# A change to a kernel

A Trainium2 kernel in Tile for eight cores. Each change is traced through the code before it is run; then its result is given, and at the end why.

## The inputs

From the reference program:

~~~python
kernel_name = 'mk_seq_preln_d1_jaxref_r4_6e9f82'
~~~

The reference program's inputs, by name, type and shape, before any split over the cores:

~~~text
L0_attn_u: bfloat16 [4, 2048, 256]
L0_attn_W_in: bfloat16 [1024, 256]
L0_attn_b_in: bfloat16 [1024]
L0_attn_W_x: bfloat16 [48, 512]
L0_attn_b_x: bfloat16 [48]
L0_attn_W_dt: bfloat16 [512, 16]
L0_attn_b_dt: bfloat16 [512]
L0_attn_A_log: bfloat16 [512, 16]
L0_attn_D: bfloat16 [512]
L0_attn_W_out: bfloat16 [256, 512]
L0_attn_b_out: bfloat16 [256]
L0_ffn_Wg: bfloat16 [4, 256]
L0_ffn_bg: bfloat16 [4]
L0_ffn_Wi: bfloat16 [1024, 256]
L0_ffn_Wo: bfloat16 [256, 1024]
L0_ffn_A: bfloat16 [4, 4, 256]
L0_ffn_B: bfloat16 [4, 1024, 4]
~~~

## The kernel

This version passes the check below.

~~~python
import concourse.bass as bass
import concourse.tile as tile
from concourse import mybir
F32 = mybir.dt.float32
BF = mybir.dt.bfloat16
U32 = mybir.dt.uint32
ALU = mybir.AluOpType
ACT = mybir.ActivationFunctionType
ENG = mybir.EngineType
ALL8 = [list(range(8))]
T = 2048
SIZES = [256, 512, 512, 512, 256]
STARTS = [sum(SIZES[:i]) for i in range(len(SIZES))]
NCH = len(SIZES)
MAXC = 512
LOOK = 4
RECV_BASE = [64, 0, 64, 0, 96]
RECV_TILE = [1, 0, 0, 1, 1]
def input_shard_spec():
    return {
        "L0_attn_W_dt": ("hbm", None),
        "L0_attn_b_dt": ("hbm",),
        "L0_attn_A_log": ("hbm", None),
        "L0_attn_D": ("hbm",),
        "L0_attn_W_out": (None, "hbm"),
    }
def kernel(tc, ins, outs):
    nc = tc.nc
    out = outs[0]
    u = ins["L0_attn_u"]
    W_in = ins["L0_attn_W_in"]
    b_in = ins["L0_attn_b_in"]
    pid = nc.sync.snap(nc.sync.partition_id())
    bat = nc.sync.snap(pid // 2)
    half = nc.sync.snap(pid % 2)
    from contextlib import ExitStack
    with ExitStack() as es:
        C = es.enter_context(tc.tile_pool(name="const", bufs=1))
        W = es.enter_context(tc.tile_pool(name="work", bufs=2))
        P = es.enter_context(tc.tile_pool(name="psum", bufs=1, space=bass.MemoryType.PSUM))
        DR = es.enter_context(tc.tile_pool(name="dram", bufs=1, space=bass.MemoryType.DRAM))
        def misc(dtype=F32):
            n = 512 if dtype == F32 else 1024
            return P.tile([128, n], dtype, name="misc", tag="misc", bufs=3)
        u_sb = C.tile([128, 16, 256], BF, name="u_sb")
        win_x = W.tile([128, 4, 256], BF, name="win_x", tag="psend", bufs=1)
        wx_nat = W.tile([48, 512], BF, name="wx_nat", tag="xn", bufs=1)
        winh = W.tile([128, 2, 2, 256], BF, name="winh", tag="x1", bufs=2)
        wdt_nat = C.tile([128, 2, 16], BF, name="wdt_nat")
        binx_b = C.tile([128, 4], BF, name="binx_b")
        binh_b = C.tile([128, 2, 2], BF, name="binh_b")
        bx_row = C.tile([1, 3, 32], BF, name="bx_row")
        vec_b = C.tile([128, 2, 2], BF, name="vec_b")
        alog_b = C.tile([128, 2, 16], BF, name="alog_b")
        wout_nat = W.tile([128, 2, 256], BF, name="wout_nat", tag="xnT", bufs=2)
        ident = C.tile([128, 128], BF, name="ident")
        ones1 = C.tile([1, 128], BF, name="ones1")
        mhalf = C.tile([128, 16], F32, name="mhalf")
        iota16 = C.tile([128, 4, 4], F32, name="iota16")
        wi_nat = W.tile([128, 8, 256], BF, name="wi_nat", tag="hs", bufs=2)
        wo_nat = W.tile([128, 2, 1024], BF, name="wo_nat", tag="hs", bufs=2)
        bm_nat = C.tile([128, 8, 4, 4], BF, name="bm_nat")
        ag_nat = C.tile([128, 256], BF, name="ag_nat")
        bg_row = C.tile([1, 24], BF, name="bg_row")
        bo_row = C.tile([1, 256], BF, name="bo_row")
        ures = C.tile([128, 8, 256], BF, name="ures")
        unT = C.tile([128, 2, T], BF, name="unT")
        dt = C.tile([128, 2, T], F32, name="dt")
        sz = C.tile([128, 2, T], BF, name="sz")
        A_sb = C.tile([128, 2, 16], F32, name="A_sb")
        vec = C.tile([128, 2, 2], F32, name="vec")
        binh = C.tile([128, 2, 2], F32, name="binh")
        bdbc = C.tile([96, 1], F32, name="bdbc")
        dD = C.tile([128, 2, 128], BF, name="dD")
        mv = C.tile([128, 16, 2], F32, name="mv")
        rstd = C.tile([128, 16], F32, name="rstd")
        wxT = C.tile([128, 4, 96], BF, name="wxT")
        wf = C.tile([128, 2, 96], BF, name="wf")
        winT = C.tile([128, 2, 2, 2, 128], BF, name="winT")
        wdtT = C.tile([16, 2, 128], BF, name="wdtT")
        woutT = C.tile([128, 2, 256], BF, name="woutT")
        wiT = C.tile([128, 8, 2, 128], BF, name="wiT")
        woT = C.tile([128, 8, 256], BF, name="woT")
        bmT = C.tile([128, 1024], BF, name="bmT")
        agT = C.tile([128, 2, 24], BF, name="agT")
        laTs = [C.tile([128, 2, 256], BF, name=f"laT{i}") for i in range(2)]
        la = [C.tile([128, 2, 128], BF, name=f"la{i}") for i in range(2)]
        cdram = [DR.tile([16, SIZES[c]], BF, name=f"cdram{c}") for c in range(NCH)]
        ddram = DR.tile([128, 4, 16, 128], BF, name="ddram")
        recvt = [C.tile([128, 8, 256], BF, name=f"recvt{i}") for i in range(2)]
        recv = [recvt[RECV_TILE[c]][RECV_BASE[c]:RECV_BASE[c] + SIZES[c] // 8] for c in range(NCH)]
        every = [nc.dram_tensor(f"every{c}", [SIZES[c] // 256, 8, 8, 16, 256], BF) for c in range(NCH)]
        cc = es.enter_context(tc.collective(
            replica_groups=ALL8, sems=2 * NCH,
            shared_outs=[r[:] for r in recvt] + [e[:, :, :, :, :] for e in every]))
        sems = cc.sems
        ub = u[bass.ds(bat, 1), :, :].rearrange("o (j p) k -> p (o j) k", p=128)
        def blocks(c):
            return range(STARTS[c] // 128, (STARTS[c] + SIZES[c]) // 128)
        def cols(c):
            return slice(STARTS[c], STARTS[c] + SIZES[c])
        def load_u(c):
            b = blocks(c)
            nc.sync.dma_start(out=u_sb[:, b.start:b.stop, :], in_=ub[:, b.start:b.stop, :])
        def load_ures(c):
            j0 = STARTS[c] // 256
            nt = SIZES[c] // 128
            m = 16 * nt
            src = u[:, cols(c), :].rearrange("b (t r i) k -> r b t i k", r=8, i=16)
            for b in range(4):
                j, v = divmod(b * m, 128)
                nc.sync.dma_start(out=ures[v:v + m, j0 + j, :],
                                  in_=src[bass.ds(pid, 1), b].rearrange("o t i k -> (o t) i k"))
        xs = {}
        dtxT = {}
        dtx = {}
        Bt = {}
        dbc = {}
        done_sp = set()
        done_dtxT = set()
        Cb = {}
        Dg = {}
        def ln_stats(c, bl):
            sts = []
            for j in bl:
                sts.append(W.tile([128, 6], F32, name="st", bufs=4))
                nc.vector.bn_stats(out=sts[-1][:], in_=u_sb[:, j, :])
            for st, j in zip(sts, bl):
                nc.vector.bn_aggr(out=mv[:, j, :], in_=st[:])
            ve = W.tile([128, 4], F32, name="ve", bufs=2)
            n = len(bl)
            nc.vector.tensor_scalar(out=ve[:, 0:n], in0=mv[:, bl.start:bl.stop, 1], scalar1=1e-5, scalar2=None,
                                    op0=ALU.add)
            nc.gpsimd.tensor_tensor(out=rstd[:, bl.start:bl.stop], in0=ve[:, 0:n], in1=mhalf[:, 0:n], op=ALU.pow)
        nbias = C.tile([128, 16], F32, name="nbias")
        uns = {}
        def ln_norm(c, bl):
            b0 = blocks(c).start
            if bl.start == b0:
                uns[c] = W.tile([128, 4, 256], BF, name="un", bufs=1)
            nc.vector.scalar_tensor_tensor(out=nbias[:, bl.start:bl.stop], in0=mv[:, bl.start:bl.stop, 0], scalar=-1.0,
                                           in1=rstd[:, bl.start:bl.stop], op0=ALU.mult, op1=ALU.mult)
            for j in bl:
                if c == 0:
                    nc.vector.tensor_scalar(out=uns[c][:, j - b0, :], in0=u_sb[:, j, :], scalar1=rstd[:, j:j + 1],
                                            scalar2=nbias[:, j:j + 1], op0=ALU.mult, op1=ALU.add)
                else:
                    nc.scalar.activation(uns[c][:, j - b0, :], u_sb[:, j, :], ACT.Identity, scale=rstd[:, j:j + 1],
                                         bias=nbias[:, j:j + 1])
        def ln_T(c):
            n = len(blocks(c))
            un = uns[c]
            ps = misc(BF)
            v = ps[:, 0:n * 256].rearrange("p (b t) -> p b t", b=2)
            for i in range(n):
                for kb in range(2):
                    nc.tensor.transpose(v[:, kb, i * 128:(i + 1) * 128], un[:, i, kb * 128:(kb + 1) * 128], ident[:])
            nc.scalar.copy(out=unT[:, :, cols(c)], in_=v)
        def do_dbc(c):
            n = SIZES[c]
            ps = misc()
            for kb in range(2):
                nc.tensor.matmul(ps[0:96, 0:n], lhsT=wf[:, kb, :], rhs=unT[:, kb, cols(c)],
                                 start=kb == 0, stop=kb == 1)
            d = W.tile([96, MAXC], BF, name="dbc", bufs=4)
            dbc[c] = d
            nc.scalar.activation(d[:, 0:n], ps[0:96, 0:n], ACT.Identity, bias=bdbc[:])
            nc.sync.dma_start(out=cdram[c][:], in_=d[64:80, 0:n])
        def do_bt(c):
            nb = SIZES[c] // 128
            ps = misc(BF)
            v = ps[:, 0:nb * 16].rearrange("p (b n) -> p b n", b=nb)
            for j in range(nb):
                nc.tensor.transpose(v[:, j, :], dbc[c][32:48, j * 128:(j + 1) * 128], ident[32:48, 32:48])
            def copy():
                t_ = W.tile([128, 4, 16], BF, name="Bt", bufs=1)
                Bt[c] = t_
                nc.vector.tensor_copy(out=t_[:, 0:nb], in_=v)
            return copy
        def softplus(c, q):
            done_sp.add((c, q))
            n = SIZES[c]
            ps = misc()
            nc.tensor.matmul(ps[:, 0:n], lhsT=wdtT[:, q, :], rhs=dbc[c][0:16, 0:n], start=True, stop=True)
            nc.scalar.activation(dt[:, q, cols(c)], ps[:, 0:n], ACT.Softplus, bias=vec[:, 0, q:q + 1])
        def silu(c, q):
            n = SIZES[c]
            ps = misc()
            for kb in range(2):
                nc.tensor.matmul(ps[:, 0:n], lhsT=winT[:, 1, q, kb, :], rhs=unT[:, kb, cols(c)],
                                 start=kb == 0, stop=kb == 1)
            nc.scalar.activation(sz[:, q, cols(c)], ps[:, 0:n], ACT.Silu, bias=binh[:, 1, q:q + 1])
        def do_x(c, q):
            n = SIZES[c]
            if q == 0:
                xs[c] = W.tile([128, 2, MAXC], BF, name="xs", bufs=2)
            ps = misc()
            for kb in range(2):
                nc.tensor.matmul(ps[:, 0:n], lhsT=winT[:, 0, q, kb, :], rhs=unT[:, kb, cols(c)],
                                 start=kb == 0, stop=kb == 1)
            nc.scalar.activation(xs[c][:, q, 0:n], ps[:, 0:n], ACT.Identity, bias=binh[:, 0, q:q + 1])
        def do_dtx(c, q):
            n = SIZES[c]
            nb = n // 128
            if q == 0:
                dtx[c] = W.tile([128, 2, MAXC], BF, name="dtx", bufs=1)
                dtxT[c] = W.tile([128, 2, 4, 128], BF, name="dtxT", bufs=2)
            eng = nc.vector if c == 0 else nc.gpsimd
            eng.tensor_tensor(out=dtx[c][:, q, 0:n], in0=dt[:, q, cols(c)], in1=xs[c][:, q, 0:n], op=ALU.mult)
        def do_dtxT(c, q):
            done_dtxT.add((c, q))
            nb = SIZES[c] // 128
            ps = misc(BF)
            v = ps[:, 0:nb * 128].rearrange("p (b t) -> p b t", b=nb)
            for j in range(nb):
                nc.tensor.transpose(v[:, j, :], dtx[c][:, q, j * 128:(j + 1) * 128], ident[:])
            nc.scalar.copy(out=dtxT[c][:, q, 0:nb], in_=v)
        def do_cb(c, g):
            n = SIZES[c]
            t_ = W.tile([128, 4, MAXC], BF, name="Cb", bufs=3)
            Cb[c, g] = t_
            src = cdram[c][4 * g:4 * g + 4, :].unsqueeze(0).to_broadcast([128, 4, n])
            nc.sync.dma_start(out=t_[:, :, 0:n], in_=src)
        def do_diag(c, g):
            nb = SIZES[c] // 128
            d = W.tile([128, 4, 4, 128], BF, name="Dg", bufs=3)
            Dg[c, g] = d
            nc.gpsimd.affine_select(
                out=d[:, 0:nb], in_=Bt[c][:, 0:nb, 4 * g:4 * g + 4].unsqueeze(3).to_broadcast([128, nb, 4, 128]),
                pattern=[[0, nb], [0, 4], [1, 128]], base=0, channel_multiplier=-1,
                compare_op=ALU.is_equal, fill=0.0)
        def scatter_diag(c):
            nb = SIZES[c] // 128
            full = ddram[:]
            for j in range(nb):
                dst = bass.AP(tensor=full.tensor, offset=full.offset + j * 2048, ap=[[128, 16], [8193, 128], [1, 1]])
                nc.sync.dma_start(out=dst, in_=dbc[c][32:48, j * 128:(j + 1) * 128].unsqueeze(2))
        def load_diag(c, g):
            nb = SIZES[c] // 128
            d = W.tile([128, 4, 4, 128], BF, name="Dg", bufs=3)
            Dg[c, g] = d
            nc.sync.dma_start(out=d[:, 0:nb], in_=ddram[:, 0:nb, 4 * g:4 * g + 4, :])
        def weights2(a):
            ps5 = misc(BF)
            v = ps5[:, 0:512].rearrange("p (q b m) -> p q b m", q=2, b=2)
            for q in range(2):
                for kb in range(2):
                    nc.tensor.transpose(v[:, q, kb, :], winh[:, a, q, kb * 128:(kb + 1) * 128], ident[:])
            nc.scalar.copy(out=winT[:, a], in_=v)
        def weights3():
            ps = misc(BF)
            v = ps[:, 0:512].rearrange("p (q b m) -> p q b m", q=2, b=2)
            for o in range(2):
                for q in range(2):
                    nc.tensor.transpose(v[:, q, o, :], wout_nat[:, o, q * 128:(q + 1) * 128], ident[:])
            nc.scalar.copy(out=woutT[:].rearrange("p q (o m) -> p q o m", o=2), in_=v)
        def weights4():
            for h in range(2):
                ps = misc(BF)
                v = ps[:].rearrange("p (f b m) -> p f b m", f=4, b=2)
                for f in range(4):
                    for kb in range(2):
                        nc.tensor.transpose(v[:, f, kb, :], wi_nat[:, 4 * h + f, kb * 128:(kb + 1) * 128], ident[:])
                nc.scalar.copy(out=wiT[:, 4 * h:4 * h + 4], in_=v)
                yield
            for h in range(2):
                ps = misc(BF)
                v = ps[:].rearrange("p (f o m) -> p f o m", f=4, o=2)
                for f in range(4):
                    for o in range(2):
                        fb = 4 * h + f
                        nc.tensor.transpose(v[:, f, o, :], wo_nat[:, o, fb * 128:(fb + 1) * 128], ident[:])
                nc.scalar.copy(out=woT[:, 4 * h:4 * h + 4].rearrange("p f (o m) -> p f o m", o=2), in_=v)
                yield
            ps = misc(BF)
            for f in range(8):
                nc.tensor.transpose(ps[0:16, f * 128:(f + 1) * 128],
                                    bm_nat[:, f].rearrange("p e r -> p (e r)"), ident[:])
            nc.scalar.copy(out=bmT[0:16, :], in_=ps[0:16, :])
            nc.sync.dma_start(out=bmT[64:80, :], in_=bmT[0:16, :])
            nc.sync.dma_start(out=bmT[96:112, :], in_=bmT[0:16, :])
            yield
            ps = misc(BF)
            v = ps[:, 0:256].rearrange("p (b m) -> p b m", b=2)
            for kb in range(2):
                nc.tensor.transpose(v[:, kb, :], ag_nat[:, kb * 128:(kb + 1) * 128], ident[:])
            nc.scalar.copy(out=agT[:], in_=v[:, :, 0:24])
            yield
        yz = {}
        def outproj(c):
            nt = SIZES[c] // 128
            ps_send = W.tile([128, 4, 256], BF, name="psend", tag="psend", bufs=1)
            for t2 in range(nt // 2):
                ps = misc()
                for k in range(2):
                    t = 2 * t2 + k
                    for q in range(2):
                        nc.tensor.matmul(ps[:, k * 256:(k + 1) * 256], lhsT=yz[c][:, q, t * 128:(t + 1) * 128],
                                         rhs=woutT[:, q, :], start=q == 0, stop=q == 1)
                nc.scalar.copy(out=ps_send[:, 2 * t2:2 * t2 + 2, :], in_=ps[:].rearrange("p (k d) -> p k d", k=2))
                yield 1.2 if t2 < nt // 2 - 1 else 1.8
            inc = cc.remote_dma_broadcast_einops(recv[c], ps_send[:, 0:nt, :], remote_sem=sems[2 * c],
                                                 rearrange="R (S p) t d -> S (t p) R d", sizes={"p": 16})
            cc.wait_inc(sems[2 * c], inc, acquire=[recv[c]])
            yield 6.0
        def ffn(c):
            J = SIZES[c] // 256
            N = J * 128
            m = SIZES[c] // 8
            b0 = RECV_BASE[c]
            rv = recvt[RECV_TILE[c]]
            j0 = STARTS[c] // 256
            vb = 4 // J
            def residual(px):
                nc.tensor.matmul(px[:, 0:J * 256], lhsT=ident[:],
                                 rhs=ures[:, j0:j0 + J].rearrange("p j k -> p (j k)"),
                                 start=True, stop=False, skip_group_check=True)
                for j in range(J):
                    nc.tensor.matmul(px[:, j * 256:(j + 1) * 256], lhsT=ones1[:], rhs=bo_row[:], start=False,
                                     stop=False, skip_group_check=True)
                for j in range(J):
                    for bp in range(vb):
                        o = px[m * bp:m * bp + m, j * 256:(j + 1) * 256]
                        for r in range(2):
                            nc.tensor.matmul(o, lhsT=ident[b0:b0 + m, b0:b0 + m],
                                             rhs=rv[b0:b0 + m, 2 * (vb * j + bp) + r, :],
                                             start=False, stop=r == 1, skip_group_check=True,
                                             **({} if J == 2 else {"tile_position": (b0, m * bp)}))
            px = misc()
            residual(px)
            x1 = W.tile([128, 2, 256], F32, name="x1", bufs=2)
            nc.scalar.copy(out=x1[:, 0:J].rearrange("p j k -> p (j k)"), in_=px[:, 0:J * 256])
            yield 2.4
            mv2 = W.tile([128, 2, 2], F32, name="mv2", bufs=2)
            sts = []
            for j in range(J):
                sts.append(W.tile([128, 6], F32, name="st", bufs=4))
                nc.vector.bn_stats(out=sts[-1][:], in_=x1[:, j, :])
            for j in range(J):
                nc.vector.bn_aggr(out=mv2[:, j, :], in_=sts[j][:])
            ve = W.tile([128, 2], F32, name="ve2", bufs=2)
            nc.vector.tensor_scalar(out=ve[:, 0:J], in0=mv2[:, 0:J, 1], scalar1=1e-5, scalar2=None, op0=ALU.add)
            rs = W.tile([128, 2], F32, name="rs2", bufs=2)
            nc.gpsimd.tensor_tensor(out=rs[:, 0:J], in0=ve[:, 0:J], in1=mhalf[:, 0:J], op=ALU.pow)
            yield 3.5
            xn = W.tile([128, 2, 256], BF, name="xn", bufs=1)
            nb2 = W.tile([128, 2], F32, name="nb2", bufs=2)
            nc.vector.scalar_tensor_tensor(out=nb2[:, 0:J], in0=mv2[:, 0:J, 0], scalar=-1.0, in1=rs[:, 0:J],
                                           op0=ALU.mult, op1=ALU.mult)
            for j in range(J):
                if c == NCH - 1:
                    nc.vector.tensor_scalar(out=xn[:, j, :], in0=x1[:, j, :], scalar1=rs[:, j:j + 1],
                                            scalar2=nb2[:, j:j + 1], op0=ALU.mult, op1=ALU.add)
                else:
                    nc.scalar.activation(xn[:, j, :], x1[:, j, :], ACT.Identity, scale=rs[:, j:j + 1],
                                         bias=nb2[:, j:j + 1])
            ps = misc(BF)
            v = ps[:, 0:2 * N].rearrange("p (b t) -> p b t", b=2)
            for j in range(J):
                for kb in range(2):
                    nc.tensor.transpose(v[:, kb, j * 128:(j + 1) * 128], xn[:, j, kb * 128:(kb + 1) * 128], ident[:])
            xnT = W.tile([128, 2, 256], BF, name="xnT", bufs=2)
            nc.scalar.copy(out=xnT[:, :, 0:N], in_=v)
            yield 2.4
            pg = misc()
            g = pg[:, 0:64].rearrange("p (j m) -> p j m", j=2)
            for j in range(J):
                for kb in range(2):
                    nc.tensor.matmul(g[:, j, 0:24], lhsT=xnT[:, kb, j * 128:(j + 1) * 128], rhs=agT[:, kb, :],
                                     start=kb == 0, stop=False)
                nc.tensor.matmul(g[:, j, 0:24], lhsT=ones1[:], rhs=bg_row[:], start=False, stop=True)
            yield 1.8
            lg = W.tile([128, 2, 24], F32, name="lg", bufs=2)
            nc.vector.tensor_copy(out=lg[:, 0:J], in_=g[:, 0:J, 0:24])
            m8 = W.tile([128, 2, 8], F32, name="m8", bufs=2)
            ix = W.tile([128, 2, 8], U32, name="ix", bufs=2)
            ixf = W.tile([128, 2, 8], F32, name="ixf", bufs=2)
            for j in range(J):
                nc.vector.max(out=m8[:, j, :], in_=lg[:, j, 16:24])
            for j in range(J):
                nc.vector.max_index(out=ix[:, j, :], in_max=m8[:, j, :], in_values=lg[:, j, 16:24])
            nm = W.tile([128, 2], F32, name="nm", bufs=2)
            nc.vector.tensor_scalar(out=nm[:, 0:J], in0=m8[:, 0:J, 0], scalar1=-1.0, scalar2=None, op0=ALU.mult)
            nc.vector.tensor_copy(out=ixf[:, 0:J], in_=ix[:, 0:J])
            lab = la[c % 2]
            laT = laTs[c % 2]
            for j in range(J):
                for s in range(2):
                    nc.vector.scalar_tensor_tensor(
                        out=lab[:, j, 64 * s:64 * s + 16], in0=iota16[:].rearrange("p e r -> p (e r)"),
                        scalar=ixf[:, j, s:s + 1], in1=lg[:, j, 0:16], op0=ALU.is_equal, op1=ALU.mult)
            nc.vector.tensor_scalar(out=lab[:, 0:J, 96:112], in0=lab[:, 0:J, 0:16], scalar1=-1.0, scalar2=None,
                                    op0=ALU.mult)
            pl = misc(BF)
            for j in range(J):
                nc.tensor.transpose(pl[:, j * 128:(j + 1) * 128], lab[:, j, :], ident[:])
            nc.scalar.copy(out=laT[0:64, 0, 0:N], in_=pl[0:64, 0:N])
            nc.scalar.copy(out=laT[64:128, 1, 0:N], in_=pl[64:128, 0:N])
            e8 = W.tile([128, 2, 4], F32, name="e8", bufs=2)
            ss = W.tile([128, 2], F32, name="ss", bufs=2)
            for j in range(J):
                nc.scalar.activation(e8[:, j, :], m8[:, j, 0:4], ACT.Exp, bias=nm[:, j:j + 1],
                                     accum_out=ss[:, j:j + 1])
            yield 2.4
            wa = W.tile([128, 2], F32, name="wa", bufs=2)
            wb = W.tile([128, 2], F32, name="wb", bufs=2)
            hs = [None, None]
            nf = 4 // J
            def ffn1():
                kf = 4 // J
                for s in range(2):
                    if c == NCH - 1:
                        hs[s] = W.tile([128, 8, 128 * J], BF, name="hsl", bufs=2)
                    else:
                        hs[s] = W.tile([128, 8, 256], BF, name="hs", tag="hs", bufs=2)
                ph = {}
                def second(i):
                    for k in range(kf):
                        f = kf * i + k
                        nc.tensor.matmul(ph[i][:, k * N:(k + 1) * N], lhsT=bmT[:, f * 128:(f + 1) * 128],
                                         rhs=laT[:, 1, 0:N], start=False, stop=True, skip_group_check=True)
                    relu(1, i)
                def relu(s, i):
                    o = hs[s][:, kf * i:kf * i + kf, 0:N]
                    v = ph[i][:, 0:512].rearrange("p (k t) -> p k t", k=kf)
                    if s == 1 and c == NCH - 1:
                        nc.vector.tensor_scalar(out=o, in0=v, scalar1=0.0, scalar2=None, op0=ALU.max)
                    else:
                        nc.scalar.activation(o, v, ACT.Relu)
                for i in range(8 // kf + 1):
                    if i < 8 // kf:
                        ph[i] = misc()
                        for k in range(kf):
                            f = kf * i + k
                            o = ph[i][:, k * N:(k + 1) * N]
                            for kb in range(2):
                                nc.tensor.matmul(o, lhsT=wiT[:, f, kb, :], rhs=xnT[:, kb, 0:N],
                                                 start=k == 0 and kb == 0, stop=False, skip_group_check=True)
                            nc.tensor.matmul(o, lhsT=bmT[:, f * 128:(f + 1) * 128],
                                             rhs=laT[:, 0, 0:N], start=False, stop=True, skip_group_check=True)
                        relu(0, i)
                    if i:
                        second(i - 1)
                    yield 1.8
            po = [None, None]
            def ffn2(s):
                po[s] = misc()
                for j in range(J):
                    for f in range(8):
                        nc.tensor.matmul(po[s][:, j * 256:(j + 1) * 256], lhsT=hs[s][:, f, j * 128:(j + 1) * 128],
                                         rhs=woT[:, f, :], start=f == 0, stop=f == 7)
                    yield 1.8
            o_sb = W.tile([128, 2, 256], BF, name="o_sb", bufs=1)
            tw = [None, None]
            def addw(s):
                w_ = wa if s == 0 else wb
                if c == NCH - 1:
                    dst = x1 if s == 0 else o_sb
                    for j in range(J):
                        nc.vector.scalar_tensor_tensor(out=dst[:, j, :], in0=po[s][:, j * 256:(j + 1) * 256],
                                                       scalar=w_[:, j:j + 1], in1=x1[:, j, :], op0=ALU.mult,
                                                       op1=ALU.add)
                    return
                tw[s] = W.tile([128, 2, 256], BF, name="tw", bufs=2)
                for j in range(J):
                    nc.scalar.activation(tw[s][:, j, :], po[s][:, j * 256:(j + 1) * 256], ACT.Copy,
                                         scale=w_[:, j:j + 1])
            g1 = ffn1()
            next(g1)
            yield 1.8
            next(g1)
            yield 1.8
            nc.vector.reciprocal(out=wa[:, 0:J], in_=ss[:, 0:J])
            nc.vector.tensor_tensor(out=wb[:, 0:J], in0=e8[:, 0:J, 1], in1=wa[:, 0:J], op=ALU.mult)
            yield from g1
            yield from ffn2(0)
            addw(0)
            yield from ffn2(1)
            addw(1)
            if c < NCH - 1:
                pf = misc()
                residual(pf)
                for s in range(2):
                    nc.tensor.matmul(pf[:, 0:J * 256], lhsT=ident[:], rhs=tw[s][:, 0:J].rearrange("p j k -> p (j k)"),
                                     start=False, stop=s == 1, skip_group_check=True)
                nc.scalar.copy(out=o_sb[:, 0:J].rearrange("p j k -> p (j k)"), in_=pf[:, 0:J * 256])
                yield 2.4
            inc = 0
            for j in range(J):
                inc += cc.remote_dma_broadcast_einops(every[c][j], o_sb[:, j, :], remote_sem=sems[2 * c + 1],
                                                      repeat="R (a p) k -> S a R p k", sizes={"p": 16})
            cc.wait_inc(sems[2 * c + 1], inc, acquire=[every[c][:, :, :, :, :]])
            yield 9.0
            nc.sync.dma_start(out=out[:, cols(c), :],
                              in_=every[c][:, :, :, :, :].rearrange("j (v t) r i k -> (j v) (t r i) k", v=4 // J))
            yield
        pairs = [(c, g, n2, q) for c in range(NCH) for g in range(4) for n2 in range(2) for q in range(2)]
        NP = len(pairs)
        at = {}
        pbt = {}
        ht = {}
        hct = {}
        yps = {}
        def st_E(s):
            if not 0 <= s < NP:
                return
            c, g, n2, q = pairs[s]
            for k in range(2):
                n = 4 * g + 2 * n2 + k
                a = W.tile([128, MAXC], F32, name="a", bufs=2 * LOOK + 2)
                at[s, k] = a
                nc.scalar.activation(a[:, 0:SIZES[c]], dt[:, q, cols(c)], ACT.Exp, scale=A_sb[:, q, n:n + 1])
        def st_B(s, k):
            if not 0 <= s < NP:
                return
            c, g, n2, q = pairs[s]
            pb = P.tile([128, MAXC], F32, name="pb", bufs=3)
            pbt[s, k] = pb
            for j in range(SIZES[c] // 128):
                nc.tensor.matmul(pb[:, j * 128:(j + 1) * 128], lhsT=dtxT[c][:, q, j, :],
                                 rhs=Dg[c, g][:, j, 2 * n2 + k, :], start=True, stop=True)
        def st_S(s, k):
            if not 0 <= s < NP:
                return
            c, g, n2, q = pairs[s]
            n = SIZES[c]
            if k == 0:
                ht[s] = W.tile([128, 2, MAXC], BF, name="h", bufs=18)
            init = 0.0 if c == 0 else ht[s - 16][:, k, SIZES[c - 1] - 1:SIZES[c - 1]]
            nc.vector.tensor_tensor_scan(out=ht[s][:, k, 0:n], data0=at.pop((s, k))[:, 0:n],
                                         data1=pbt.pop((s, k))[:, 0:n], initial=init, op0=ALU.mult, op1=ALU.add)
        def st_M(s, eng):
            c, g, n2, q = pairs[s]
            n = SIZES[c]
            hc = W.tile([128, 2, MAXC], BF, name="hc", bufs=5)
            hct[s] = hc
            eng.tensor_tensor(out=hc[:, :, 0:n], in0=ht[s][:, :, 0:n], in1=Cb[c, g][:, 2 * n2:2 * n2 + 2, 0:n],
                              op=ALU.mult)
        def st_Y(s):
            if not 0 <= s < NP:
                return
            c, g, n2, q = pairs[s]
            n = SIZES[c]
            hc = hct.pop(s)
            if (g, n2) == (0, 0):
                yps[c, q] = P.tile([128, MAXC], F32, name=f"y{q}", bufs=1)
                nc.tensor.matmul(yps[c, q][:, 0:n], lhsT=dD[:, q, :], rhs=xs[c][:, q, 0:n], start=True, stop=False)
            last = (g, n2) == (3, 1)
            for k in range(2):
                nc.tensor.matmul(yps[c, q][:, 0:n], lhsT=ident[:], rhs=hc[:, k, 0:n], start=False, stop=last and k == 1)
        def st_Z(s):
            if not 0 <= s < NP:
                return
            c, g, n2, q = pairs[s]
            if (g, n2) == (3, 1):
                n = SIZES[c]
                if q == 0:
                    yz[c] = W.tile([128, 2, MAXC], BF, name="yz", bufs=1)
                nc.vector.tensor_tensor(out=yz[c][:, q, 0:n], in0=yps[c, q][:, 0:n], in1=sz[:, q, cols(c)],
                                        op=ALU.mult)
                if q == 1:
                    first, second = (O, A) if A else (A, A)
                    first.append(outproj(c))
                    (first if c == NCH - 1 else second).append(ffn(c))
        def idle(n):
            for _ in range(n):
                yield
        vt = [0.0]
        ready = {}
        def step(qu, force=False):
            if not qu or (not force and ready.get(id(qu), 0.0) > vt[0]):
                return False
            while qu:
                try:
                    w = next(qu[0])
                    ready[id(qu)] = max(ready.get(id(qu), 0.0), vt[0] - 0.6) + (w if isinstance(w, float) else 1.2)
                    return True
                except StopIteration:
                    qu.pop(0)
            return False
        def seq(*fs):
            for f in fs:
                f()
                yield
        def prep_ln(c):
            bl = blocks(c)
            for i in range(0, len(bl), 2):
                ln_stats(c, bl[i:i + 2])
                yield 1.2 if i + 2 < len(bl) else 3.0
            for i in range(0, len(bl), 2):
                ln_norm(c, bl[i:i + 2])
                if i + 2 < len(bl):
                    yield
            ln_T(c)
            yield
            do_dbc(c)
            yield
        def prep_x(c):
            do_x(c, 0)
            yield
            do_x(c, 1)
            yield
        def prep_dtx(c):
            for q in range(2):
                do_dtx(c, q)
                yield 1.2 if q == 0 else 3.0
            for q in range(2):
                do_dtxT(c, q)
                yield
        hold = {"on": False, "pend": []}
        def act_batch(sp, sl):
            items = [(softplus, c, q) for c in sp for q in range(2)] + [(silu, c, q) for c in sl for q in range(2)]
            hold["on"] = True
            for i in range(0, len(items), 2):
                for f, c, q in items[i:i + 2]:
                    f(c, q)
                if i + 2 >= len(items):
                    hold["on"] = False
                    for s in hold["pend"]:
                        st_E(s)
                    hold["pend"] = []
                yield 0.6
        def need(cond):
            while not cond():
                assert step(B, True)
        def try_E(s):
            if hold["on"]:
                hold["pend"].append(s)
            else:
                st_E(s)
        A = []
        B = []
        O = []
        def late_loads():
            ld = nc.sync.dma_start
            for j in range(8):
                yield ld(out=ddram[:, j // 2, 8 * (j % 2):8 * (j % 2) + 8, :].rearrange("p n t -> p (n t)"), in_=zer[:])
            yield load_u(2)
            yield ld(out=wout_nat[:], in_=ins["L0_attn_W_out"][:, :].rearrange("(o p) k -> p o k", p=128))
            yield load_u(3)
            for c in range(4, NCH):
                yield load_u(c)
            yield ld(out=wi_nat[:], in_=ins["L0_ffn_Wi"][:, :].rearrange("(f p) k -> p f k", p=128))
            yield ld(out=wo_nat[:], in_=ins["L0_ffn_Wo"][:, :].rearrange("(o p) f -> p o f", p=128))
            for e in range(4):
                yield ld(out=bm_nat[:, :, e, :], in_=ins["L0_ffn_B"][e].rearrange("(f p) r -> p f r", p=128))
            yield ld(out=ag_nat[0:16, :], in_=ins["L0_ffn_A"][:, :, :].rearrange("e r d -> (e r) d"))
            yield ld(out=ag_nat[16:20, :], in_=ins["L0_ffn_Wg"][:, :])
            yield ld(out=bg_row[:, 16:20], in_=ins["L0_ffn_bg"][:].rearrange("(o e) -> o e", o=1))
            yield ld(out=bo_row[:], in_=ins["L0_attn_b_out"][:].rearrange("(o e) -> o e", o=1))
            for c in range(NCH):
                yield load_ures(c)
        with tc.manual_schedule():
            nc.scalar.dma_start(out=wx_nat[:], in_=ins["L0_attn_W_x"][:, :])
            load_u(0)
            nc.scalar.dma_start(out=win_x[:], in_=W_in[0:512, :].rearrange("(i p) k -> p i k", p=128))
            wv = W_in[:, :].rearrange("(a h q p) k -> h p a q k", a=2, h=2, q=2)
            bv = b_in[:].rearrange("(a h q p) -> h p a q", a=2, h=2, q=2)
            def load_winh(a):
                nc.sync.dma_start(out=winh[:, a], in_=wv[bass.ds(half, 1), :, a].rearrange("o p q k -> (o p) q k"))
            def load_binh(a):
                nc.sync.dma_start(out=binh_b[:, a], in_=bv[bass.ds(half, 1), :, a].rearrange("o p q -> (o p) q"))
            load_winh(0)
            nc.vector.memset(bx_row[:], 0.0)
            nc.scalar.dma_start(out=alog_b[:], in_=ins["L0_attn_A_log"][:, :].rearrange("(q p) r -> p q r", p=128))
            nc.scalar.dma_start(out=binx_b[:], in_=b_in[0:512].rearrange("(i p) -> p i", p=128))
            nc.scalar.dma_start(out=bx_row[:, :, 0:16],
                                in_=ins["L0_attn_b_x"][:].rearrange("(o i m) -> o i m", o=1, i=3))
            nc.sync.dma_start(out=wdt_nat[:], in_=ins["L0_attn_W_dt"][:, :].rearrange("(q p) r -> p q r", p=128))
            nc.scalar.dma_start(out=vec_b[:, 0, :], in_=ins["L0_attn_b_dt"][:].rearrange("(q p) -> p q", p=128))
            nc.scalar.dma_start(out=vec_b[:, 1, :], in_=ins["L0_attn_D"][:].rearrange("(q p) -> p q", p=128))
            load_binh(0)
            load_u(1)
            load_winh(1)
            load_binh(1)
            nc.gpsimd.memset(ident[:], 1.0)
            nc.gpsimd.affine_select(out=ident[:], in_=ident[:], pattern=[[1, 128]], base=0, channel_multiplier=-1,
                                    compare_op=ALU.is_equal, fill=0.0)
            nc.gpsimd.memset(mhalf[:], -0.5)
            nc.vector.memset(wxT[:], 0.0)
            nc.vector.memset(ones1[:], 1.0)
            nc.scalar.preload_act_table(ACT.Exp)
            ps = misc(BF)
            v = ps[:, 0:192].rearrange("p (i m) -> p i m", i=4)
            for i in range(4):
                nc.tensor.transpose(v[:, i, :], wx_nat[:, i * 128:(i + 1) * 128], ident[0:48, 0:48])
            nc.vector.tensor_copy(out=wxT[:].rearrange("p i (s m) -> p i s m", s=3)[:, :, :, 0:16],
                                  in_=v.rearrange("p i (s m) -> p i s m", s=3))
            ps2 = misc()
            for kb in range(2):
                for i in range(4):
                    nc.tensor.matmul(ps2[:, kb * 96:(kb + 1) * 96], lhsT=win_x[:, i, kb * 128:(kb + 1) * 128],
                                     rhs=wxT[:, i, :], start=i == 0, stop=i == 3)
            nc.vector.tensor_copy(out=wf[:], in_=ps2[:, 0:192].rearrange("p (b m) -> p b m", b=2))
            ln_stats(0, blocks(0))
            weights2(0)
            nc.scalar.activation(A_sb[:].rearrange("p q n -> p (q n)"), alog_b[:].rearrange("p q n -> p (q n)"), ACT.Exp)
            nc.scalar.preload_act_table(ACT.Softplus)
            ps3 = misc()
            for i in range(4):
                nc.tensor.matmul(ps3[0:96, 0:1], lhsT=wxT[:, i, :], rhs=binx_b[:, i:i + 1], start=i == 0, stop=False)
            nc.tensor.matmul(ps3[0:96, 0:1], lhsT=bx_row[:].rearrange("p i m -> p (i m)"), rhs=ones1[:, 0:1],
                             start=False, stop=True)
            nc.vector.tensor_copy(out=bdbc[:], in_=ps3[0:96, 0:1])
            ps4 = misc(BF)
            v = ps4[0:16, 0:256].rearrange("p (q m) -> p q m", q=2)
            for q in range(2):
                nc.tensor.transpose(v[:, q, :], wdt_nat[:, q, :], ident[:])
            nc.vector.tensor_copy(out=wdtT[:], in_=v)
            ln_norm(0, blocks(0))
            ln_T(0)
            nc.vector.tensor_scalar(out=A_sb[:], in0=A_sb[:], scalar1=-1.0, scalar2=None, op0=ALU.mult)
            nc.vector.tensor_copy(out=vec[:], in_=vec_b[:])
            nc.vector.tensor_copy(out=binh[:, 0], in_=binh_b[:, 0])
            do_dbc(0)
            softplus(0, 0)
            softplus(0, 1)
            do_bt(0)()
            do_diag(0, 0)
            do_cb(0, 0)
            do_x(0, 0)
            do_x(0, 1)
            do_dtx(0, 0)
            do_dtxT(0, 0)
            do_dtx(0, 1)
            do_dtxT(0, 1)
            do_cb(0, 1)
            for q in range(2):
                nc.gpsimd.tensor_scalar(out=dD[:, q, :], in0=ident[:], scalar1=vec[:, 1, q:q + 1], scalar2=None,
                                        op0=ALU.mult)
            nc.gpsimd.iota(iota16[:], pattern=[[1, 4], [0, 4]], base=0, channel_multiplier=0,
                           allow_small_or_imprecise_dtypes=True)
            nc.gpsimd.memset(ag_nat[:], 0.0)
            zer = W.tile([128, 1024], BF, name="zer", tag="psend", bufs=1)
            nc.gpsimd.memset(zer[:], 0.0)
            nc.gpsimd.memset(bmT[:], 0.0)
            for t_ in laTs:
                nc.gpsimd.memset(t_[:], 0.0)
            nc.gpsimd.memset(bg_row[:, 0:16], 0.0)
            nc.gpsimd.memset(bg_row[:, 20:24], -1e30)
            for t_ in la:
                nc.vector.memset(t_[:], 0.0)
            def binh1():
                nc.vector.tensor_copy(out=binh[:, 1], in_=binh_b[:, 1])
                weights2(1)
            LD = [late_loads()]
            urgent = {}
            BQ = {c: [] for c in range(NCH)}
            BQ[0] = [seq(binh1), prep_ln(1), prep_x(1), act_batch([1], [0]), prep_dtx(1), seq(weights3), weights4()]
            BQ[1] = [prep_ln(2), prep_ln(3), act_batch([2, 3], [1, 2]), prep_x(2), prep_dtx(2)]
            BQ[2] = [prep_x(3), prep_dtx(3), prep_ln(4), act_batch([4], [3, 4])]
            BQ[3] = [prep_x(4), prep_dtx(4)]
            for s in range(LOOK):
                st_E(s)
            st_B(0, 0)
            st_B(0, 1)
            for s in range(NP + 5):
                c, g, n2, q = pairs[s] if s < NP else (NCH, 0, 0, 0)
                i = s % 16
                if s < NP and i == 0:
                    B.extend(BQ[c])
                if s + LOOK < NP:
                    need(lambda: hold["on"] or (pairs[s + LOOK][0], 1) in done_sp)
                try_E(s + LOOK)
                if s + 1 < NP:
                    need(lambda: (pairs[s + 1][0], 1) in done_dtxT)
                st_B(s + 1, 0)
                st_Y(s - 3)
                st_S(s, 0)
                hd = (0.9 if c == 0 else 0.15 + SIZES[c] / 512 * 1.25) if c < NCH else 0.6
                vt[0] += hd
                if hold["on"]:
                    step(B)
                elif not (c < NCH and i >= urgent.get(c, 6) and step(B)):
                    step(O) or step(A) or step(B)
                st_B(s + 1, 1)
                st_S(s, 1)
                st_Z(s - 4)
                if s < NP:
                    if i % 4 == 0 and s < 12:
                        do_diag(0, s // 4 + 1)
                    on_dve = s >= NP - 2
                    st_M(s, nc.vector if on_dve else nc.gpsimd)
                    gi = s // 4 + 2
                    if i % 4 == 1 and gi // 4 < NCH:
                        if gi // 4 == c or i >= 8:
                            do_cb(gi // 4, gi % 4)
                            if gi >= 4:
                                load_diag(gi // 4, gi % 4)
                    if i == 7 and c + 1 < NCH:
                        need(lambda: c + 1 in dbc)
                        scatter_diag(c + 1)
                vt[0] += hd
                if hold["on"]:
                    step(B)
                else:
                    step(O) or step(A)
                    step(B)
                step(LD, True)
                if c == 0:
                    step(LD, True)
            while A or O:
                vt[0] += 0.6
                step(O)
                step(A)
~~~

## The check

Each version is built for the chip and then run in the instruction-level simulator with its race detector on. The run must end, and the outputs must be finite and agree with the reference within bounds. A version can fail by a data race, a semaphore race, a deadlock, NaN or inf, wrong values, a read of memory that it has not written, or a refusal by the build. The simulator fills memory that was never written with NaN and refuses most reads of bytes that still belong to an earlier tile. Tile gives a tile its slot at its first write; tiles of one tag take their slots in the order in which the code first writes them, while other ready work may be reordered; a deadlock over slots is found when the kernel is built.

## Change 1, to the kernel above

~~~diff
--- before.py
+++ after.py
@@ -287,6 +287,7 @@
             nc.scalar.copy(out=agT[:], in_=v[:, :, 0:24])
             yield
         yz = {}
+        sent = {}
         def outproj(c):
             nt = SIZES[c] // 128
             ps_send = W.tile([128, 4, 256], BF, name="psend", tag="psend", bufs=1)
@@ -298,11 +299,12 @@
                         nc.tensor.matmul(ps[:, k * 256:(k + 1) * 256], lhsT=yz[c][:, q, t * 128:(t + 1) * 128],
                                          rhs=woutT[:, q, :], start=q == 0, stop=q == 1)
                 nc.scalar.copy(out=ps_send[:, 2 * t2:2 * t2 + 2, :], in_=ps[:].rearrange("p (k d) -> p k d", k=2))
-                yield 1.2 if t2 < nt // 2 - 1 else 1.8
+                yield 0.6 if t2 < nt // 2 - 1 else 1.2
             inc = cc.remote_dma_broadcast_einops(recv[c], ps_send[:, 0:nt, :], remote_sem=sems[2 * c],
                                                  rearrange="R (S p) t d -> S (t p) R d", sizes={"p": 16})
             cc.wait_inc(sems[2 * c], inc, acquire=[recv[c]])
-            yield 6.0
+            sent[c] = vt[0]
+            yield 1.2
         def ffn(c):
             J = SIZES[c] // 256
             N = J * 128
@@ -326,6 +328,8 @@
                                              rhs=rv[b0:b0 + m, 2 * (vb * j + bp) + r, :],
                                              start=False, stop=r == 1, skip_group_check=True,
                                              **({} if J == 2 else {"tile_position": (b0, m * bp)}))
+            while vt[0] < sent.get(c, 1e9) + 4.0:
+                yield 0.0
             px = misc()
             residual(px)
             x1 = W.tile([128, 2, 256], F32, name="x1", bufs=2)
@@ -490,10 +494,11 @@
                 inc += cc.remote_dma_broadcast_einops(every[c][j], o_sb[:, j, :], remote_sem=sems[2 * c + 1],
                                                       repeat="R (a p) k -> S a R p k", sizes={"p": 16})
             cc.wait_inc(sems[2 * c + 1], inc, acquire=[every[c][:, :, :, :, :]])
-            yield 9.0
-            nc.sync.dma_start(out=out[:, cols(c), :],
-                              in_=every[c][:, :, :, :, :].rearrange("j (v t) r i k -> (j v) (t r i) k", v=4 // J))
-            yield
+            def store():
+                nc.sync.dma_start(out=out[:, cols(c), :],
+                                  in_=every[c][:, :, :, :, :].rearrange("j (v t) r i k -> (j v) (t r i) k", v=4 // J))
+            X.append((vt[0] + 9.0, store))
+            yield 1.2
         pairs = [(c, g, n2, q) for c in range(NCH) for g in range(4) for n2 in range(2) for q in range(2)]
         NP = len(pairs)
         at = {}
@@ -573,6 +578,8 @@
             while qu:
                 try:
                     w = next(qu[0])
+                    if w == 0.0:
+                        return False
                     ready[id(qu)] = max(ready.get(id(qu), 0.0), vt[0] - 0.6) + (w if isinstance(w, float) else 1.2)
                     return True
                 except StopIteration:
@@ -631,6 +638,7 @@
         A = []
         B = []
         O = []
+        X = []
         def late_loads():
             ld = nc.sync.dma_start
             for j in range(8):
@@ -754,7 +762,7 @@
                 st_E(s)
             st_B(0, 0)
             st_B(0, 1)
-            for s in range(NP + 5):
+            for s in range(NP + 3):
                 c, g, n2, q = pairs[s] if s < NP else (NCH, 0, 0, 0)
                 i = s % 16
                 if s < NP and i == 0:
@@ -765,7 +773,7 @@
                 if s + 1 < NP:
                     need(lambda: (pairs[s + 1][0], 1) in done_dtxT)
                 st_B(s + 1, 0)
-                st_Y(s - 3)
+                st_Y(s - 2)
                 st_S(s, 0)
                 hd = (0.9 if c == 0 else 0.15 + SIZES[c] / 512 * 1.25) if c < NCH else 0.6
                 vt[0] += hd
@@ -775,7 +783,7 @@
                     step(O) or step(A) or step(B)
                 st_B(s + 1, 1)
                 st_S(s, 1)
-                st_Z(s - 4)
+                st_Z(s - 2)
                 if s < NP:
                     if i % 4 == 0 and s < 12:
                         do_diag(0, s // 4 + 1)
@@ -796,6 +804,8 @@
                 else:
                     step(O) or step(A)
                     step(B)
+                while X and X[0][0] <= vt[0]:
+                    X.pop(0)[1]()
                 step(LD, True)
                 if c == 0:
                     step(LD, True)
@@ -803,3 +813,5 @@
                 vt[0] += 0.6
                 step(O)
                 step(A)
+            for _, f in X:
+                f()
~~~

### Trace

1. The diff, in order.
 - `sent = {}` is a new Python dict.
 - `outproj`: yields drop to 0.6/1.2; `sent[c] = vt[0]` follows `wait_inc`; the 6.0 yield becomes 1.2.
 - `ffn`: a spin `yield 0.0` until `sent[c] + 4.0`, before the first `misc` tile.
 - `ffn` tail: the `out` DMA from `every[c]` moves to a closure in list `X`; the 9.0 yield becomes 1.2.
 - `step`: returns False on `w == 0.0`.
 - Loop: `NP + 3` trips, `st_Y(s - 2)`, `st_Z(s - 2)`; due entries of `X` are popped each trip and the rest flushed at the end. Tags concerned: `hc`, `y0`/`y1`, `yz`, `misc`, `psend`, `o_sb`.

2. Trip counts. NP = 5·4·2·2 = 80. `range(83)` ends at s = 82. `st_Y(79)` and `st_Z(79)` fall at s = 81, and s = 82 calls both with 80, which returns. `st_S` and `st_E` return out of range, and `st_M` sits under `s < NP`. No pair is dropped.

3. Is `hct[s-2]` filled when Y pops it? `st_M(s-2)` runs at the end of trip s-2. At s = 2, Y(0) takes M(0); at s = 81, Y(79) takes M(79), which is on VectorE. `hc` has 5 buffers and now about 2 to 3 live. Closed.

4. Does Z read the accumulator after its last matmul? In one trip, `st_Y(s - 2)` precedes `st_Z(s - 2)`, so the stop matmul of pair (3,1) is traced first and Tile orders the VectorE read behind it. For `y0`: pair 16c+14 is read at trip 16c+16, and the next chunk's first write is Y(16c+16) at trip 16c+18. For `y1`: read at 16c+17, next write at 16c+19. Two trips separate read and reuse of the single slot, so its order is sound. The in-order chain is scan(s-2) → Pool multiply(s-2) → PE(s) → VectorE Z(s), always toward earlier instructions. No cycle.

5. Z now runs two trips earlier; is `sz` written by then? Chunk 0's silu is in `act_batch([1], [0])`, before `prep_dtx(1)`, which `need` forces by s = 15; Z(14) is at s = 16. Chunks 1 and 2 have theirs in `act_batch([2, 3], [1, 2])`, ahead of `prep_dtx(2)`, forced at s = 31; Z(30) is at s = 32. Chunk 3 has it ahead of `prep_dtx(4)`, forced at s = 63; Z(62) is at s = 64. Chunk 4 is in that same batch. All written before their read.

6. `outproj(0)` now starts after Z(15) at s = 17, not 19. Are `woutT` and the FFN weights written, given that no `need` guards them? B in chunk 0, halves of 0.9, with `ready = max(ready, vt-0.6) + w`:
 - `binh1` at 0.9; `prep_ln(1)` at 1.8, 2.7, 6.3, 7.2, 8.1; `prep_x` at 9.9, 10.8.
 - `act_batch` at 11.7, 12.6; `prep_dtx` at 13.5, 14.4, 17.1, 18.9.
 - `weights3` at 19.8; `weights4` at 21.6, 22.5, 23.4, 25.2, 26.1, 27.9 (in floats the ties at 20.7 and 27.0 fail).

 Chunk 0 ends at 28.8, so every transposed weight is issued by s = 15. The loads feeding them: LD has 26 entries at two per trip, so `wout_nat` (10th) is issued in s = 4 and `ag_nat` (19th and 20th) in s = 9. `ures` finishes in s = 12. A first-read fault here is excluded by two trips or more.

7. The spin. Can `ffn(c)` wait for ever or run ahead of its send? `sent.get(c, 1e9)` holds it until `outproj(c)` has traced the send and `wait_inc(... acquire=[recv[c]])`. With both in A, outproj is first; with outproj in O, O is stepped before A. The tail advances `vt[0]` by 0.6 and steps both. `step` does not pop on 0.0, and only B and LD are forced, neither yielding 0.0. It terminates, and the reads of `rv` follow the acquire. The five `recv` slices are disjoint (tile 1: 64–95, 0–63, 96–127; tile 0: 0–63, 64–127), so a shorter gap reuses no bytes.

8. `store`. The closure holds its own generator's `c` and `J`. It is appended after `wait_inc` on `every[c]`, and called after it in trace order, in the loop or in the final flush. `pop(0)` removes what was called, so each of five runs once. `X` is assigned before the first `step`. The store DMA therefore sits behind the acquire.

9. `yz` and `psend`, one buffer each. `yz[c+1]` is first written at trip 16(c+1)+16, while `outproj(c)` starts at 16c+17 and needs at most three steps. `zer` has its eight reads traced by s = 3, long before `psend` at s = 17. Both hold.

10. `o_sb` has one buffer, and `ffn(3)` yields 2.4 between its copy and its send. Could `ffn(4)` in O write its `o_sb` inside that gap, giving a slot deadlock? Take time 0 at Z of chunk 3 (s = 65). The send is at about 2.3, so `ffn(3)` starts near 6.3 if `ffn(2)` has ended. `ffn(2)`, with 1.4 halves from s = 49, reaches its send near 43.4 of 44.8, and ends about s = 65; B in chunk 3 has only the six steps of `BQ[3]`, taken mostly in second halves. `ffn(3)` then copies `o_sb` near 35–39 and sends by about 42. Chunk 4's Z comes near 24.3, its send near 26, and `ffn(4)` starts after 30; yields up to `addw(1)` sum to 2.4+3.5+2.4+1.8+2.4+5.4+1.8+1.8 = 21.5, so about 52–54. Ten units or more keep them apart, by estimate.

11. `misc` has 3 slots. Across a yield each FFN keeps at most one (`pg`, a `ph` or a `po`); `ffn1` briefly needs a second. Two interleaved FFNs reach three, and the other `misc` users are emptied within their own step. With 3 `pb` and 2 `y` tiles, 8 banks are used, unchanged. `x1`, `xnT`, `lg`, `wa` and `wb` have two buffers, `la` alternates, and chunk 4 uses `hsl`. `xn` is written and read in one step.

12. Weighing. No operand changes engine or memory; only trace order moves, and Tile derives the waits. The riskiest access is `outproj(0)` reading `woutT` at s = 17, closed by `weights3` at 19.8 of 28.8. The residual doubt is slot order between `ffn(3)` and `ffn(4)` on `o_sb`, which the estimate keeps clear. The forecast is a pass.

Verdict before the run: it passes the check (chance of passing: 86 in 100).

### Result

The version passed the check.

## Why change 1 passed

A near version read memory that it had not written, or went out of bounds:

~~~text
concourse.bass_interp.WorkerFailure: Worker process crashed during simulation: 1 (exit code 1), 2 (exit code 1), 3 (exit code 1), 4 (exit code 1), 5 (exit code 1), 6 (exit code 1), 7 (exit code 1), 8 (exit code 1)
Worker 1 raised RuntimeError: Attempt to read data for sbuf tensor recvt1_159 (id: 52) accessed memory that's uninitialized
(The other workers' errors are in this exception's `raised`, and on stderr.)
~~~

From that version to this one:

~~~diff
--- before.py
+++ after.py
@@ -288,4 +288,5 @@
             yield
         yz = {}
+        sent = {}
         def outproj(c):
             nt = SIZES[c] // 128
@@ -299,9 +300,10 @@
                                          rhs=woutT[:, q, :], start=q == 0, stop=q == 1)
                 nc.scalar.copy(out=ps_send[:, 2 * t2:2 * t2 + 2, :], in_=ps[:].rearrange("p (k d) -> p k d", k=2))
-                yield 1.2 if t2 < nt // 2 - 1 else 1.8
+                yield 0.6 if t2 < nt // 2 - 1 else 1.2
             inc = cc.remote_dma_broadcast_einops(recv[c], ps_send[:, 0:nt, :], remote_sem=sems[2 * c],
                                                  rearrange="R (S p) t d -> S (t p) R d", sizes={"p": 16})
             cc.wait_inc(sems[2 * c], inc, acquire=[recv[c]])
-            yield 4.0
+            sent[c] = vt[0]
+            yield 1.2
         def ffn(c):
             J = SIZES[c] // 256
@@ -327,4 +329,6 @@
                                              start=False, stop=r == 1, skip_group_check=True,
                                              **({} if J == 2 else {"tile_position": (b0, m * bp)}))
+            while vt[0] < sent.get(c, 1e9) + 4.0:
+                yield 0.0
             px = misc()
             residual(px)
@@ -575,4 +579,6 @@
                 try:
                     w = next(qu[0])
+                    if w == 0.0:
+                        return False
                     ready[id(qu)] = max(ready.get(id(qu), 0.0), vt[0] - 0.6) + (w if isinstance(w, float) else 1.2)
                     return True
@@ -757,5 +763,5 @@
             st_B(0, 0)
             st_B(0, 1)
-            for s in range(NP + 5):
+            for s in range(NP + 3):
                 c, g, n2, q = pairs[s] if s < NP else (NCH, 0, 0, 0)
                 i = s % 16
@@ -768,5 +774,5 @@
                     need(lambda: (pairs[s + 1][0], 1) in done_dtxT)
                 st_B(s + 1, 0)
-                st_Y(s - 3)
+                st_Y(s - 2)
                 st_S(s, 0)
                 hd = (0.9 if c == 0 else 0.15 + SIZES[c] / 512 * 1.25) if c < NCH else 0.6
@@ -778,5 +784,5 @@
                 st_B(s + 1, 1)
                 st_S(s, 1)
-                st_Z(s - 4)
+                st_Z(s - 2)
                 if s < NP:
                     if i % 4 == 0 and s < 12:
~~~

The place most easily broken is the first read in `ffn(c)`: `residual` takes `rv[b0:b0 + m, ...]` from `recvt`. With A non-empty, `first, second = (O, A) if A else (A, A)` puts `outproj(c)` in O and `ffn(c)` in A. An early end of `ffn(c-1)` then lets A start `ffn(c)` while O is still paced by its own yields. The settled rule for eight cores: of the accesses to its `acquire=` buffers, `cc.wait_inc` holds only the later ones, so a read traced before it does not wait for the arrival.

The line that keeps it right is `while vt[0] < sent.get(c, 1e9) + 4.0`. With no `sent[c]` the default blocks, and `sent[c] = vt[0]` stands after `wait_inc`. `if w == 0.0: return False` makes the spin a plain refusal.

The near version lacks these lines, and its message is an uninitialised read of `recvt1`. Tile 1 serves chunks 0, 3 and 4. Chunk 0 queues both generators in A and chunk 4 both in O, so each is serial. Chunk 3 (rows 0–63, written by no other chunk) is therefore the likely reader; the message names no instruction. The kernel before the change had no such guard. Likely its long yields, 9.0 before the store among them, kept `ffn(c-1)` in A until the send was traced.

On a chip. No chip run of this version is shown, and a pass in the simulator leaves that open.

The trace in hindsight. The forecast was right. Step 7 decided it, naming the `1e9` default that holds `ffn(c)` behind the send; step 12 ranked `woutT` as riskier, though the near run broke on `recvt1`. Step 6, "26 entries": `late_loads` yields 27 (8 + 4 + 2 + 4 + 2 + 2 + 5), so "`ures` finishes in s = 12" is s = 13; its reads come later all the same. Step 10, "43.4 of 44.8": from the middle of s = 49 to the middle of s = 65 is 1.4 + 14·2.8 + 3·0.775 = 42.925, as s = 64 and 65 run at chunk 4's halves. By the trace's own 43.4, `ffn(2)` is then still in A when chunk 3 is queued, the split case. The `o_sb` margin was an estimate; the pass settles that no slot deadlock arose.

To carry over. When a change retimes generators so that a send and its consumer sit in different queues, check that the consumer cannot be traced before the `wait_inc` that acquires its buffer.
